# A change to a kernel

A Trainium2 kernel in raw Bass. Each change is traced through the code before it is run; then its result is given, and at the end why.

## The inputs

From the reference program:

~~~python
kernel_name = 'mk_conv_seq_d4_conv_nhwc512_r4_6b8c22'
~~~

The reference program's inputs, by name, type and shape:

~~~text
x: float32 [8, 16, 16, 128]
L0_conv_gn_gamma: float32 [128]
L0_conv_gn_beta: float32 [128]
L0_conv_wq: float32 [128, 128]
L0_conv_bq: float32 [128]
L0_conv_wk: float32 [128, 128]
L0_conv_bk: float32 [128]
L0_conv_wv: float32 [128, 128]
L0_conv_bv: float32 [128]
L1_conv_Wq: float32 [128, 16]
L1_conv_bq: float32 [16]
L1_conv_Wk: float32 [128, 16]
L1_conv_bk: float32 [16]
L1_conv_Wv: float32 [128, 128]
L1_conv_bv: float32 [128]
L1_conv_gamma: float32 [1]
L2_conv_Wb: float32 [128, 16]
L2_conv_Wc: float32 [128, 16]
L2_conv_Wd: float32 [128, 128]
L2_conv_gamma: float32 [1]
L3_conv_w_q: float32 [128, 128]
L3_conv_b_q: float32 [128]
L3_conv_w_k: float32 [128, 128]
L3_conv_b_k: float32 [128]
L3_conv_w_v: float32 [128, 128]
L3_conv_b_v: float32 [128]
L3_conv_w_o: float32 [128, 128]
L3_conv_b_o: float32 [128]
~~~

## The kernel

This version passes the check below. Parts that the changes do not touch are left out, as marked.

~~~python
import numpy as np
import concourse.bass as bass
from concourse import mybir
from contextlib import ExitStack
IMAGES, SIDE, C = 8, 16, 128
TOK = SIDE * SIDE
TILES = TOK // 128
GROUPS = 16
GN_EPS = 1e-3
DQK = C // 8
HEADS, DH = 8, 16
PSIDE = SIDE // 2
PTOK = PSIDE * PSIDE
# ... lines 14 to 22 stand in the diff
BIG = float(2 ** 100)
def constants():
    n = np.full(PSIDE, 3.0)
    n[-1] = 2.0
    f = {"ident": np.eye(128), "group_avg": np.kron(np.eye(GROUPS), np.full((C // GROUPS,) * 2, 0.5 * GROUPS / C)),
         "inv_count": np.broadcast_to((1.0 / np.outer(n, n)).reshape(1, PTOK), (128, PTOK))}
    left, right = np.zeros((128, 128)), np.zeros((128, TILES * STRIP))
    rows = np.kron(np.eye(STRIP // SIDE), np.ones((1, SIDE)))
    left[:MASK_ROWS - 1], left[MASK_ROWS - 1] = np.tile(rows, STRIPS), 1.0
    right[:MASK_ROWS - 1], right[MASK_ROWS - 1] = np.tile(rows, TILES) * BIG, -BIG
    b = {"mask_left": left, "mask_right": right}
    return {k: v.astype(np.float32) for k, v in f.items()}, {k: v.astype(np.float32) for k, v in b.items()}
def arrange(i):
    def column(v):
        out = np.zeros((128, 1), np.float32)
        out[:v.shape[0], 0] = v
# ... lines 39 to 65 stand in the diff
    ALU, ACT, AX = mybir.AluOpType, mybir.ActivationFunctionType, mybir.AxisListType
    x_v = x.rearrange("b (t a) w c -> (a w) b t c", t=TILES)
    out_v = out.rearrange("b (t a) w c -> b (a w) t c", t=TILES)
    ctx = ExitStack()
    with ctx:
        def sb(name, shape, dt=f32):
            return ctx.enter_context(nc.sbuf_tensor(name, shape, dt))
        def sem(name):
            return ctx.enter_context(nc.semaphore(name))
        CONST_F, CONST_B, W0, W12, W3 = range(5)
        packed = [sb(f"packed{n}", [128, ap.shape[1]], bf16 if n == CONST_B else f32) for n, (ap, _) in enumerate(packs)]
        part = {name: packed[n][:, a:b] for n, (_, where) in enumerate(packs) for name, (a, b) in where.items()}
        ident, group_avg, inv_count = part["ident"], part["group_avg"], part["inv_count"]
        mask_l, mask_r = part["mask_left"][0:MASK_ROWS, :], part["mask_right"][0:MASK_ROWS, :]
        x_all = sb("x_all", [128, IMAGES, TILES, C])
        x_in = [x_all[:, g] for g in range(IMAGES)]
        xT = [sb(f"xT{g}", [128, TOK]) for g in range(IMAGES)]
        qT = [sb(f"qT{g}", [128, 2, TOK]) for g in range(IMAGES)]
        v = [sb(f"v{g}", [128, TILES, C]) for g in range(IMAGES)]
        prob = [sb(f"prob{g}", [128, TILES, 512]) for g in range(IMAGES)]
        probT = [sb(f"probT{g}", [128, TILES, 512]) for g in range(IMAGES)]
        negmax = [sb(f"negmax{g}", [128, TILES, HEADS]) for g in range(IMAGES)]
        total = [sb(f"total{g}", [128, TILES]) for g in range(IMAGES)]
        inv = [sb(f"inv{g}", [128, TILES, HEADS]) for g in range(IMAGES)]
        stats = sb("stats", [128, IMAGES, 2, 3])
        means = sb("means", [128, IMAGES])
        spread = sb("spread", [128, IMAGES, 2])
        scale_gn, shift_gn = sb("scale_gn", [128, IMAGES]), sb("shift_gn", [128, IMAGES])
# ... lines 94 to 143 stand in the diff
        s_x = [sem(f"x_loaded{g}") for g in range(IMAGES)]
        s_y = sem("y_stored")
        s_warm, s_half, s_zero = sem("warm_up_set"), sem("half_set"), sem("zeros_set")
        s_gated, s_bias = sem("gates_applied"), sem("biases_scaled")
        s_norm, s_moments, s_rstd, s_factors, s_normed = (sem(n) for n in (
# ... lines 149 to 188 stand in the diff
                nc.gpsimd.tensor_tensor(var_gn[:, at], var_gn[:, at], neg_half[:, :], ALU.pow).then_inc(s_rstd, 1)
            pool.wait_ge(s_packed[W12], 16)
            pool.wait_ge(s_packed[W0], 16)
            for w, gate in (("w1v", "gamma1"), ("w2v", "gamma2")):
# ... lines 193 to 216 stand in the diff
                    nc.gpsimd.tensor_tensor(w[:, :, 0:PSIDE - 1], w[:, :, 0:PSIDE - 1], xi[:, :, 2::2], ALU.add)\
                        .then_inc(s_pool, 1)
                    pool.wait_ge(s_pool, first + 2)
                    nc.gpsimd.tensor_tensor(p, w[:, 0::2, :], w[:, 1::2, :], ALU.add).then_inc(s_pool, 1)
                    pool.wait_ge(s_pool, first + 3)
                    nc.gpsimd.tensor_tensor(p[:, 0:PSIDE - 1, :], p[:, 0:PSIDE - 1, :], w[:, 2::2, :], ALU.add).then_inc(s_pool, 1)
                    pool.wait_ge(s_pool, first + 4)
                    nc.gpsimd.tensor_tensor(p, p, view(inv_count, PSIDE), ALU.mult).then_inc(s_pool, 1)
        @block.scalar
        def _(act):
            act.dma_start(packed[CONST_F][:, :], packs[CONST_F][0]).then_inc(s_packed[CONST_F], 16)
            for g in range(2, IMAGES, 4):
                act.dma_start(x_all[:, g:g + 2], x_v[:, g:g + 2]).then_inc(s_x[g], 16)
            act.dma_start(packed[W12][:, :], packs[W12][0]).then_inc(s_packed[W12], 16)
            act.dma_start(packed[CONST_B][:, :], packs[CONST_B][0]).then_inc(s_packed[CONST_B], 16)
            act.dma_start(packed[W3][:, :], packs[W3][0]).then_inc(s_packed[W3], 16)
            def normalise(g):
                act.wait_ge(s_factors, 2 * (g // HALF + 1))
                raw = view(psum("xT", 0, g - g % 2)[:, :], 2)[:, g % 2, :] if g < HALF else xT[g][:, :]
                nc.scalar.activation(xT[g][:, :], raw, ACT.Identity, bias=shift_gn[:, g:g + 1], scale=scale_gn[:, g:g + 1])\
                    .then_inc(*(drained_by("xT", 0, g - 1) if g < HALF and g % 2 else (s_normed, 1)))
            def values(layer, g):
                wait_filled(act, "v", layer, g)
                nc.scalar.activation(v[g][:, :, :], view(psum("v", layer, g)[:, 0:TOK], TILES), ACT.Copy)\
                    .then_inc(*drained_by("v", layer, g))
            def queries_keys(layer, g):
                wait_filled(act, "qk", layer, g)
                for n in range(2 * 2):
                    to, ps = qT[g + n // 2][0:DQK, n % 2, :], psum("qk", layer, g)[STRIP * n:STRIP * n + DQK, 0:TOK]
                    if layer == 1:
                        last = nc.scalar.activation(to, ps, ACT.Relu, bias=part[("bq1", "bk1")[n % 2]][0:DQK])
                    else:
                        last = nc.scalar.activation(to, ps, ACT.Copy)
                last.then_inc(*drained_by("qk", layer, g))
            def exponentials(layer, g):
                keys = keys_of(layer)
                act.wait_ge(s_max, nth("scores", layer, g))
                for t in range(TILES):
# ... lines 255 to 281 stand in the diff
                wait_filled(act, "xT", 0, g)
                for n in range(2):
                    last = nc.scalar.activation(xT[g + n][:, :], view(psum("xT", 0, g)[:, :], 2)[:, n, :], ACT.Copy)
                last.then_inc(*drained_by("xT", 0, g))
            for step, layer, g in sequence:
                if step == "norm":
                    normalise(g)
                if step == "qk" and layer > 0:
# ... lines 290 to 327 stand in the diff
            def link(ins):
                ins.then_inc(s_norm, 1)
                steps[0] += 1
                dve.wait_ge(s_norm, steps[0])
            def moments(g):
                (wait_filled if g < HALF else wait_drained)(dve, "xT", 0, g - g % 2)
                raw = view(psum("xT", 0, g - g % 2)[:, :], 2)[:, g % 2, :] if g < HALF else xT[g][:, :]
                nc.vector.bn_stats(stats[:, g, :, :], raw).then_inc(s_moments, 1)
            def deviations(g):
                at = slice(g, g + HALF)
# ... lines 338 to 345 left out
                nc.vector.tensor_tensor(spread[:, at, :], spread[:, at, :], stats[:, at, :, 2], ALU.add)\
                    .then_inc(*drained_by("group mean", 0, g))
            def variances(g):
                at = slice(g, g + HALF)
                wait_filled(dve, "group var", 0, g)
                nc.vector.tensor_reduce(out=var_gn[:, at], in_=psum("group var", 0, g)[:, 0:2 * HALF].rearrange("p (g h) -> p g h", h=2),
                                        op=ALU.add, axis=AX.X).then_inc(*drained_by("group var", 0, g))
                dve.wait_ge(s_packed[W0], 16)
                link(nc.vector.tensor_scalar(means[:, at], means[:, at], -1.0, part["gn_gamma"], ALU.mult, ALU.mult))
            def factors(g):
                at = slice(g, g + HALF)
# ... lines 357 to 362 left out
                nc.vector.tensor_scalar(part["bq3"], part["bq3"], float(DH) ** -0.5, None, ALU.mult).then_inc(s_bias, 1)
# ... lines 364 to 369 left out
            def maxima(layer, g):
                wait_filled(dve, "scores", layer, g)
                nc.vector.tensor_reduce(out=negmax[g][:, :, 0], in_=view(psum("scores", layer, g)[:, 0:TILES * keys_of(layer)], TILES),
                                        op=ALU.max, axis=AX.X, negate=True).then_inc(s_max, 1)
            def scale_prob(layer, g):
                wait_drained(dve, "scores", layer, g)
                nc.vector.reciprocal(inv[g][:, :, 0], total[g][:, :]).then_inc(s_inv, 1)
                dve.wait_ge(s_inv, nth("scale", layer, g))
                p = prob[g][:, :, 0:TOK]
                nc.vector.tensor_tensor(p, p, inv[g][:, :, 0:1].broadcast_to([128, TILES, TOK]), ALU.mult).then_inc(s_scaled, 1)
            def turn_windows(g):
                wait_drained(dve, "scores", 1, g)
                nc.vector.reciprocal(inv[g][:, :, 0], total[g][:, :]).then_inc(s_turn, 1)
                dve.wait_ge(s_turn, TURN_STEPS * g + 1)
                p = prob[g][:, :, 0:STRIP]
                nc.vector.tensor_tensor(p, p, inv[g][:, :, 0:1].broadcast_to([128, TILES, STRIP]), ALU.mult).then_inc(s_turn, 1)
                dve.wait_ge(s_turn, TURN_STEPS * g + 2)
                dve.wait_ge(s_windows, g + 1)
                for s in range(STRIPS):
                    at = slice(STRIP * s, STRIP * s + STRIP)
                    last = nc.vector.transpose(windows[g][at, :, at], p[at])
                last.then_inc(s_turn, 1)
            def update(layer, g):
                wait_filled(dve, "o", layer, g)
                ps = psum("o", layer, g)[:, 0:TOK]
                if layer < 2:
                    last = nc.vector.scalar_tensor_tensor(out=xT[g][:, :], in0=ps, scalar=part[("bv0", "bv1")[layer]],
                                                          in1=xT[g][:, :], op0=ALU.add, op1=ALU.add)
# ... lines 398 to 420 stand in the diff
            moments(HALF)
            variances(0)
            moments(HALF + 1)
            moments(HALF + 2)
            factors(0)
            moments(HALF + 3)
            deviations(HALF)
            variances(HALF)
            factors(HALF)
            for step, layer, g in sequence:
                if step == "qk" and layer == 0:
# ... lines 432 to 475 stand in the diff
            def averages(kind, g, of):
                mm(begin(kind, 0, g)[:, 0:2 * HALF], group_avg, of, start=True, stop=True).then_inc(*filled_by(kind, 0, g))
            def image_ready(layer, g):
                if layer == 0 and g < HALF and g % 2:
                    wait_drained(pe, "xT", 0, g - 1)
                elif layer == 0:
                    pe.wait_ge(s_normed, g // 2 + 1 if g < HALF else g - HALF // 2 + 1)
                else:
                    wait_drained(pe, "o", layer - 1, g)
            def project(layer, g):
# ... lines 486 to 495 left out
                last.then_inc(*filled_by("qk", layer, g))
            def values(layer, g):
# ... lines 498 to 502 left out
            def score(layer, g):
# ... lines 504 to 508 left out
                for t in range(TILES):
                    at = slice(128 * t, 128 * t + 128)
                    if layer == 1:
                        for s in range(STRIPS):
                            rows = slice(128 * t + STRIP * s, 128 * t + STRIP * s + STRIP)
# ... lines 514 to 517 left out
                last.then_inc(*filled_by("scores", layer, g))
            def turn_prob(layer, g):
                ps = begin("probT", layer, g)
                pe.wait_ge(s_scaled, nth("scale", layer, g))
# ... lines 522 to 524 left out
                last.then_inc(*filled_by("probT", layer, g))
            def apply(layer, g):
# ... lines 527 to 529 left out
                else:
                    wait_drained(pe, "probT", layer, g)
                vals = v[g]
                ps = begin("o", layer, g)
                for k in range(TILES):
                    if layer == 1:
                        last = mm(ps[:, 128 * k:128 * k + 128], vals[:, k, :], windows[g][:, k, :],
                                  start=True, stop=True)
                    else:
# ... lines 539 to 606 stand in the diff
                ps = begin("xT", 0, g)
                for n in range(2 * TILES):
                    last = transpose(ps[:, 128 * n:128 * n + 128], x_in[g + n // TILES][:, n % TILES, :], ident)
                last.then_inc(*filled_by("xT", 0, g))
            def group_means(g):
                pe.wait_ge(s_moments, g + HALF)
# ... lines 613 to 623 left out
            pe.wait_ge(s_packed[CONST_F], 16)
# ... lines 625 to 636 left out
            pe.wait_ge(s_packed[W0], 16)
            for step, layer, g in sequence:
                if step == "qk":
                    project(layer, g)
                if step == "group var":
                    group_variances(g)
                if step == "v":
                    if layer == 1 and g == 0:
# ... lines 645 to 657 stand in the diff
                if step == "kv":
# ... lines 659 to 676 stand in the diff
    import numpy as _np
    import ml_dtypes as _mld
    import concourse.bacc as _bacc
    from concourse import mybir as _mybir
    from concourse.bass_utils import run_bass_kernel_spmd as _run
    nc = _bacc.Bacc("TRN2", target_bir_lowering=False, num_devices=1)
# ... lines 683 to 686 left out
    for n, group in enumerate(groups):
        where, at = {}, 0
# ... lines 689 to 695 left out
        packs.append((nc.dram_tensor(f"in_pack{n}_dram", a.shape, _mybir.dt.from_np(a.dtype), kind="ExternalInput").ap(), where))
# ... lines 697 to 701 left out
~~~

## The check

Each version is built for the chip and then run in the instruction-level simulator with its race detector on. The run must end, and the outputs must be finite and agree with the reference within bounds. A version can fail by a data race, a semaphore race, a deadlock, NaN or inf, wrong values, a read of memory that it has not written, or a refusal by the build. The simulator fills memory that was never written with NaN and refuses most reads of bytes that still belong to an earlier tile.

## Change 1, to the kernel above

~~~diff
--- before.py
+++ after.py
@@ -14,9 +14,11 @@
 HKEY = PTOK // HEADS
 KEYS = HKEY * HEADS
 STRIPS, STRIP = 4, 32
-HALVES = HEADS // STRIPS
-HTOK = TOK // HEADS
-PAIRS = HEADS // 2
+TWO = HEADS // STRIPS
+PAIR = 2
+HEADS2 = PAIR * HEADS
+PAIRS = IMAGES // 2
+FIRST_SCORES = 7
 BANKS = 8
 MASK_ROWS = STRIP // SIDE + 1
 HALF = IMAGES // 2
@@ -39,27 +41,19 @@
         return out
     def everywhere(v):
         return np.broadcast_to(v.reshape(1, -1), (128, v.size))
-    def strips(w):
-        out = np.zeros((w.shape[0], HEADS, STRIP), np.float32)
-        out[:, :, 0:DH] = w.reshape(-1, HEADS, DH)
-        return out.reshape(w.shape[0], HALVES * 128)
-    def pair(k, v):
-        both = np.stack([k.reshape(-1, HEADS, DH), v.reshape(-1, HEADS, DH)], axis=2)
-        return np.repeat(both[:, :, None], STRIPS, axis=2)
     def strip(w):
         return np.concatenate([w, np.zeros((w.shape[0], STRIP - w.shape[1]), np.float32)], axis=1)
-    bq3 = strips(i["L3_conv_b_q"].reshape(1, C)).reshape(HALVES, 128)
-    bkv3 = pair(i["L3_conv_b_k"], i["L3_conv_b_v"]).reshape(HEADS, 128).T
     return [
         {"w0q": i["L0_conv_wq"], "w0k": i["L0_conv_wk"], "w0v": i["L0_conv_wv"],
          "gn_gamma": column(i["L0_conv_gn_gamma"]), "gn_beta": column(i["L0_conv_gn_beta"]),
          "bq0": column(i["L0_conv_bq"]), "bk0": column(i["L0_conv_bk"]), "bv0": column(i["L0_conv_bv"]),
          "bq1": column(i["L1_conv_bq"]), "bk1": column(i["L1_conv_bk"]), "bv1": column(i["L1_conv_bv"]),
-         "gamma1": everywhere(i["L1_conv_gamma"]), "gamma2": everywhere(i["L2_conv_gamma"]), "bq3": bq3.T},
+         "gamma1": everywhere(i["L1_conv_gamma"]), "gamma2": everywhere(i["L2_conv_gamma"]),
+         "bq3": column(i["L3_conv_b_q"])},
         {"w1q": strip(i["L1_conv_Wq"]), "w1k": strip(i["L1_conv_Wk"]), "w1v": i["L1_conv_Wv"],
          "w2q": strip(i["L2_conv_Wb"]), "w2k": strip(i["L2_conv_Wc"]), "w2v": i["L2_conv_Wd"]},
-        {"w3q": strips(i["L3_conv_w_q"]), "w3o": i["L3_conv_w_o"], "bo3": column(i["L3_conv_b_o"]), "bkv3": bkv3,
-         "w3kv": pair(i["L3_conv_w_k"], i["L3_conv_w_v"]).reshape(128, HEADS * 128)},
+        {"w3q": i["L3_conv_w_q"], "w3k": i["L3_conv_w_k"], "w3v": i["L3_conv_w_v"], "w3o": i["L3_conv_w_o"],
+         "bk3": column(i["L3_conv_b_k"]), "bo3": column(i["L3_conv_b_o"]), "bv3": everywhere(i["L3_conv_b_v"])},
     ]
 def build(nc, x, packs, out):
     f32, bf16 = mybir.dt.float32, mybir.dt.bfloat16
@@ -94,50 +88,74 @@
         var_gn, neg_half = sb("var_gn", [128, IMAGES]), sb("neg_half", [128, HALF])
         warm, warm_up = sb("warm", [128, 1]), sb("warm_up", [128, TOK], bf16)
         poolT = [sb(f"poolT{i}", [128, 2, PSIDE, PSIDE]) for i in range(IMAGES // 2)]
-        kdiag = [sb(f"kdiag{i}", [128, STRIPS, 2 * HEADS * KEYS]) for i in range(IMAGES // 2)]
-        vdiag = [sb(f"vdiag{i}", [128, 2 * HEADS, 2, DH]) for i in range(IMAGES // 2)]
+        q3 = [sb(f"q3_{i}", [128, PAIR, TOK]) for i in range(PAIRS)]
+        kT = [sb(f"kT{i}", [128, PAIR * PTOK]) for i in range(PAIRS)]
+        vt = [sb(f"vt{i}", [128, C]) for i in range(PAIRS)]
+        kdiag = [sb(f"kdiag{i}", [128, TWO, HEADS, PAIR * PTOK]) for i in range(PAIRS)]
+        vdiag = sb("vdiag", [128, PAIRS, HEADS2, TWO, DH + 1])
+        inv3 = sb("inv_pv", [128, PAIRS, STRIPS, HEADS])
+        on = [sb(f"on{i}", [128, PAIR * TILES, C]) for i in range(PAIRS)]
+        oT = [sb(f"oT{i}", [128, PAIR * TILES, 128]) for i in range(PAIRS)]
+        k_dram = [nc.dram_tensor(f"k_rows{i}", (128, PAIR * PTOK), f32, kind="Internal").ap() for i in range(PAIRS)]
+        v_dram = [nc.dram_tensor(f"v_rows{i}", (PAIR * PTOK, C), f32, kind="Internal").ap() for i in range(PAIRS)]
         windows = [probT[g][:, 1, 0:TOK].rearrange("p (t q) -> p t q", t=TILES) for g in range(IMAGES)]
         poolW = [prob[g][:, 0, 0:SIDE * PSIDE].rearrange("p (h w) -> p h w", w=PSIDE) for g in range(IMAGES)]
-        oT, y, xb = [qT[g][:, 0, :] for g in range(IMAGES)], x_in, [qT[g][:, 1, :] for g in range(IMAGES)]
+        y, xb = x_in, [qT[g][:, 1, :] for g in range(IMAGES)]
         bank = [ctx.enter_context(nc.psum_tensor(f"bank{b}", [128, 512], f32)) for b in range(BANKS)]
         steps = [("norm", 0, 0), ("qk", 0, 4), ("v", 0, 3), ("scores", 0, 3), ("scale", 0, 2), ("probT", 0, 3), ("o", 0, 6)]
         steps += [("qk", 1, 1), ("v", 1, 1), ("scores", 1, 2), ("turn", 1, 2), ("o", 1, 2)]
         steps += [("qk", 2, 1), ("v", 2, 1), ("scores", 2, 3), ("scale", 2, 2), ("probT", 2, 2), ("o", 2, 2)]
-        steps += [("pool", 3, 1), ("kv", 3, 3), ("q", 3, 3), ("vd", 3, 1), ("scores3", 3, 1), ("share3", 3, 2), ("probT3", 3, 2),
-                  ("xb", 3, 1), ("pv", 3, 1), ("x", 3, 2), ("y", 3, 6)]
+        steps += [("pool", 3, 1)]
         due, start = [], 0
         for n, (kind, layer, distance) in enumerate(steps):
             start += distance
             for g in range(IMAGES):
-                if kind not in ("kv", "vd") and (kind, layer) not in (("qk", 1), ("qk", 2)):
+                if (kind, layer) not in (("qk", 1), ("qk", 2)):
                     due.append((start + g, -n, kind, layer, g))
                 elif g % 2:
                     due.append((start + g, -n, kind, layer, g - 1))
+        period = [("scores", 0), ("turn3", 1), ("copy3", 1), ("soft0", 0), ("pv2", 1), ("exp0", 0), ("share2", 1), ("q", -1), ("soft1", 0),
+                  ("pv3", 1), ("share3", 1), ("turn0", 0), ("copy0", 0), ("exp1", 0), ("kv", -2), ("values", -2), ("soft2", 0), ("o", 1), ("turn1", 0),
+                  ("exp2", 0), ("copy1", 0), ("y", 1), ("soft3", 0), ("out", 1), ("turn2", 0), ("exp3", 0),
+                  ("copy2", 0), ("xb", 0), ("pv0", 0), ("share0", 0), ("pv1", 0), ("share1", 0)]
+        for n, (kind, behind) in enumerate(period):
+            for p in range(PAIRS):
+                due.append((start + FIRST_SCORES + PAIR * (p + behind + n / len(period)), -n - len(steps), kind, 3, PAIR * p))
         sequence = [task[2:] for task in sorted(due)]
         sequence.insert(sequence.index(("qk", 1, 0)), ("setup", 1, 0))
         sequence.insert(sequence.index(("qk", 0, 1)), ("group var", 0, HALF))
         order = [("xT", 0, 0), ("xT", 0, 2)]
         order += [("xT", 0, 4), ("group mean", 0, 0), ("xT", 0, 6), ("group var", 0, 0)]
         order += [("group mean", 0, HALF)]
-        parts_of = {"kv": ("kv0", "kv1"), "scores3": ("scores0", "scores1"), "probT3": ("probT0", "probT1"),
-                    "norm": (), "scale": (), "turn": (), "pool": (), "setup": (), "xb": (), "share3": ()}
+        no_bank = {(kind, layer) for kind, layer, _ in steps if kind in ("norm", "scale", "turn", "pool")} | {("setup", 1)}
+        home = {**{f"scores{r}": r for r in range(STRIPS)}, "y": 0, "turn0": 4, "turn1": 5, "turn2": 4, "turn3": 5,
+                "pv0": 6, "pv1": 7, "pv2": 6, "pv3": 5, "q": 7, "kv": 7, "o": 6}
         for step, layer, g in sequence:
-            order += [(kind, layer, g) for kind in parts_of.get(step, (step,))]
-        place = {tile: n for n, tile in enumerate(order)}
+            if layer == 3:
+                parts = [f"scores{r}" for r in range(STRIPS)] if step == "scores" else [step] if step in home else []
+                order += [(kind, layer, g) for kind in parts]
+            elif (step, layer) not in no_bank:
+                order += [(step, layer, g)]
+        place, uses, ring = {}, [0] * BANKS, 0
+        for tile in order:
+            b = home[tile[0]] if tile[1] == 3 else ring % BANKS
+            ring += tile[1] < 3
+            uses[b] += 1
+            place[tile] = b, uses[b]
         filled = [sem(f"filled{b}") for b in range(BANKS)]
         drained = [sem(f"drained{b}") for b in range(BANKS)]
         def psum(kind, layer, g=0):
-            return bank[place[kind, layer, g] % BANKS]
+            return bank[place[kind, layer, g][0]]
         def filled_by(kind, layer, g=0):
-            return filled[place[kind, layer, g] % BANKS], 1
+            return filled[place[kind, layer, g][0]], 1
         def drained_by(kind, layer, g=0):
-            return drained[place[kind, layer, g] % BANKS], 1
-        def count(kind, layer, g=0):
-            return place[kind, layer, g] // BANKS + 1
+            return drained[place[kind, layer, g][0]], 1
         def wait_filled(eng, kind, layer, g=0):
-            eng.wait_ge(filled[place[kind, layer, g] % BANKS], count(kind, layer, g))
+            b, n = place[kind, layer, g]
+            eng.wait_ge(filled[b], n)
         def wait_drained(eng, kind, layer, g=0):
-            eng.wait_ge(drained[place[kind, layer, g] % BANKS], count(kind, layer, g))
+            b, n = place[kind, layer, g]
+            eng.wait_ge(drained[b], n)
         def view(ap, n):
             return ap.rearrange("p (n f) -> p n f", n=n)
         s_packed = [sem(f"packed_loaded{n}") for n in range(len(packs))]
@@ -149,40 +167,63 @@
             "norm_step", "channel_moments", "inverse_deviations", "norm_factors", "x_normed"))
         s_windows, s_turn = sem("windows_cleared"), sem("window_step")
         s_max, s_inv, s_scaled = (sem(n) for n in ("max_ready", "inv_ready", "prob_scaled"))
-        s_strips_act = sem("kdiag_strips_by_scalar")
         s_pool, s_xb = sem("pool_step"), sem("output_bias_added")
-        s_strips, s_max3, s_exp3, s_inv3, s_share3 = (sem(n) for n in (
-            "kdiag_strips_by_vector", "max3_ready", "exp3_ready", "inv3_step", "prob3_scaled"))
+        s_key_rows, s_val_rows = sem("key_channels_ready"), sem("value_tokens_ready")
+        s_rows_out = [sem(f"rows_in_dram{i}") for i in range(PAIRS)]
+        s_keys, s_vals = [sem(f"keys_placed{i}") for i in range(PAIRS)], [sem(f"values_placed{i}") for i in range(PAIRS)]
+        s_max3, s_exp3, s_inv3 = (sem(n) for n in ("max3_ready", "exp3_ready", "inv3_ready"))
         def nth(step, layer, g):
-            return [(s, l, n) for s, l, n in sequence if s == step].index((step, layer, g)) + 1
+            return [(s, l, n) for s, l, n in sequence if s == step and l < 3].index((step, layer, g)) + 1
         def keys_of(layer):
             return STRIP if layer == 1 else TOK
-        def kv_strip(g, k, b):
-            at, half = slice(STRIP * b, STRIP * b + STRIP), HEADS // 2
-            to = kdiag[g // 2][at, b, :].rearrange("p (j c m) -> p c j m", c=HEADS, m=HKEY)[:, half * k:half * k + half, :, :]
-            return to, prob[g + k][at, 1, :].rearrange("p (c j m) -> p c j m", c=half, m=HKEY)
+        units = [(step, g) for step, layer, g in sequence if layer == 3]
+        def unit(kind, g, r):
+            return [(s[:-1], n, int(s[-1])) for s, n in units if s[:-1] == kind and s[-1].isdigit()].index((kind, g, r)) + 1
+        def prob3(g, r):
+            return prob[g + r // 2][:, r % 2, :]
+        def probT3(g, r):
+            return probT[g + r // 2][:, r % 2, :]
         POOL_STEPS, TURN_STEPS = 5, 3
-        DVE_STRIPS = 1
-        EARLY, LATE = 2, 2
         block = ctx.enter_context(nc.Block())
-        def clear_kdiag(eng, g):
-            at = slice(g % 2 * HEADS * KEYS, (g % 2 + 1) * HEADS * KEYS)
-            eng.memset(kdiag[g // 2][:, :, at], 0.0).then_inc(s_zero, 1)
         @block.sync
         def _(sp):
             for g in range(0, IMAGES, 4):
                 sp.dma_start(x_all[:, g:g + 2], x_v[:, g:g + 2]).then_inc(s_x[g], 16)
             sp.dma_start(packed[W0][:, :], packs[W0][0]).then_inc(s_packed[W0], 16)
-            for g in range(IMAGES):
-                wait_drained(sp, "y", 3, g)
-                sp.dma_start(out_v[g], y[g][:, :, :]).then_inc(s_y, 16)
+            for step, layer, g in sequence:
+                if step == "kv":
+                    i = g // PAIR
+                    sp.wait_ge(s_key_rows, i + 1)
+                    sp.dma_start(k_dram[i], kT[i][:, :]).then_inc(s_rows_out[i], 16)
+                if step == "values":
+                    i = g // PAIR
+                    sp.wait_ge(s_val_rows, i + 1)
+                    sp.dma_start(v_dram[i], vt[i][:, :]).then_inc(s_rows_out[i], 16)
+                    if i == 0:
+                        sp.wait_ge(s_zero, PAIRS + 1 + TWO)
+                    sp.wait_ge(s_rows_out[i], 32)
+                    rows = k_dram[i].rearrange("(c e) n -> e c n", e=DH)
+                    for c in range(HEADS):
+                        sp.dma_start(kdiag[i][DH * c:DH * c + DH, c % TWO, :, :], rows).then_inc(s_keys[i], 16)
+                    rows = v_dram[i].rearrange("(j m) (c e) -> (m c) j e", m=HEADS, e=DH)
+                    for x in range(TWO):
+                        sp.dma_start(vdiag[KEYS * x:KEYS * x + KEYS, i, :, x, 0:DH], rows).then_inc(s_vals[i], 16)
+                if step == "out":
+                    wait_drained(sp, "y", 3, g)
+                    for k in range(PAIR):
+                        sp.dma_start(out_v[g + k], y[g + k][:, :, :]).then_inc(s_y, 16)
             sp.wait_ge(s_y, 16 * IMAGES)
         @block.gpsimd
         def _(pool):
             nc.gpsimd.memset(neg_half[:, :], -0.5).then_inc(s_half, 1)
             pool.wait_ge(s_half, 1)
-            for g in range(EARLY, IMAGES - LATE):
-                clear_kdiag(nc.gpsimd, g)
+            for i in range(PAIRS):
+                nc.gpsimd.memset(kdiag[i][:, :, :, :], 0.0).then_inc(s_zero, 1)
+            nc.gpsimd.memset(vdiag[:, :, :, :, :], 0.0).then_inc(s_zero, 1)
+            pool.wait_ge(s_zero, PAIRS + 1)
+            for x in range(TWO):
+                nc.gpsimd.memset(vdiag[KEYS * x:KEYS * x + KEYS, :, :, x, DH:], 1.0).then_inc(s_zero, 1)
+                pool.wait_ge(s_zero, PAIRS + 2 + x)
             for n in range(2):
                 wait_drained(pool, "group var", 0, n * HALF)
                 at = slice(n * HALF, (n + 1) * HALF)
@@ -193,24 +234,14 @@
                 nc.gpsimd.tensor_scalar(part[w], part[w], part[gate], None, ALU.mult).then_inc(s_gated, 1)
             for g in range(IMAGES):
                 nc.gpsimd.memset(windows[g], 0.0).then_inc(s_windows, 1)
-            for late in range(IMAGES - LATE, IMAGES):
-                clear_kdiag(nc.gpsimd, late)
-            for i in range(IMAGES // 2):
-                nc.gpsimd.memset(vdiag[i][:, :, :, :], 0.0).then_inc(s_zero, 1)
             for step, layer, g in sequence:
-                if step == "share3":
-                    pool.wait_ge(s_inv3, 2 * (g + 1))
-                    for t in range(TILES):
-                        p = view(prob[g][:, t, :], HEADS)
-                        nc.gpsimd.tensor_tensor(p, p, inv[g][:, t, :].unsqueeze(2).broadcast_to([128, HEADS, KEYS]), ALU.mult)\
-                            .then_inc(s_share3, 1)
                 if step == "xb":
-                    wait_filled(pool, "scores1", 3, g)
-                    nc.gpsimd.tensor_scalar(xb[g], xT[g][:, :], part["bo3"], None, ALU.add).then_inc(s_xb, 1)
+                    for k in range(PAIR):
+                        nc.gpsimd.tensor_scalar(xb[g + k], xT[g + k][:, :], part["bo3"], None, ALU.add).then_inc(s_xb, 1)
                 if step == "pool":
                     wait_drained(pool, "o", 2, g)
                     xi = xT[g][:, :].rearrange("p (h w) -> p h w", w=SIDE)
-                    w, p = poolW[g], poolT[g // 2][:, g % 2, :, :]
+                    w, p = poolW[g], poolT[g // PAIR][:, g % PAIR, :, :]
                     first = g * POOL_STEPS
                     nc.gpsimd.tensor_tensor(w[:, :, :], xi[:, :, 0::2], xi[:, :, 1::2], ALU.add).then_inc(s_pool, 1)
                     pool.wait_ge(s_pool, first + 1)
@@ -255,27 +286,24 @@
                     last = nc.scalar.activation(prob[g][:, t, 0:keys], psum("scores", layer, g)[:, keys * t:keys * t + keys],
                                                 ACT.Exp, bias=negmax[g][:, t, 0:1], accum_out=total[g][:, t:t + 1])
                 last.then_inc(*drained_by("scores", layer, g))
-            def kv_strips(g):
-                for k in range(2):
-                    wait_drained(act, f"kv{k}", 3, g)
-                    for b in range(DVE_STRIPS, STRIPS):
-                        last = nc.scalar.activation(*kv_strip(g, k, b), ACT.Copy)
-                last.then_inc(s_strips_act, 1)
             def queries3(g):
                 wait_filled(act, "q", 3, g)
-                for a in range(HALVES):
-                    last = nc.scalar.activation(qT[g][:, a, :], psum("q", 3, g)[:, TOK * a:TOK * a + TOK], ACT.Identity,
-                                                bias=part["bq3"][:, a:a + 1], scale=float(DH) ** -0.5)
-                last.then_inc(*drained_by("q", 3, g))
-            def values3(g):
-                wait_filled(act, "vd", 3, g)
-                ps = psum("vd", 3, g)[:, 0:2 * PAIRS * STRIP].rearrange("p (i e) -> p i e", e=STRIP)
-                vd = vdiag[g // 2][:, :, :, :].rearrange("p (i two) c e -> p i two c e", two=2)
-                for c2 in range(2):
-                    for odd in range(2):
-                        last = nc.scalar.activation(vd[KEYS * c2:KEYS * c2 + KEYS, :, odd, c2, :],
-                                                    ps[KEYS * odd:KEYS * odd + KEYS, :, DH:], ACT.Copy)
-                last.then_inc(*drained_by("vd", 3, g))
+                nc.scalar.activation(q3[g // PAIR][:, :, :], view(psum("q", 3, g)[:, :], PAIR), ACT.Identity, bias=part["bq3"],
+                                     scale=float(DH) ** -0.5).then_inc(*drained_by("q", 3, g))
+            def keys3(g):
+                wait_filled(act, "kv", 3, g)
+                nc.scalar.activation(kT[g // PAIR][:, :], psum("kv", 3, g)[:, 0:PAIR * PTOK], ACT.Identity, bias=part["bk3"])\
+                    .then_inc(s_key_rows, 1)
+            def exponential3(g, r):
+                wait_drained(act, f"scores{r}", 3, g)
+                nc.scalar.activation(prob3(g, r), prob3(g, r), ACT.Exp).then_inc(s_exp3, 1)
+            def copy3(g, r):
+                wait_filled(act, f"turn{r}", 3, g)
+                nc.scalar.activation(probT3(g, r), psum(f"turn{r}", 3, g)[:, :], ACT.Copy).then_inc(*drained_by(f"turn{r}", 3, g))
+            def outputs3(g):
+                wait_filled(act, "o", 3, g)
+                nc.scalar.activation(oT[g // PAIR][:, :, :], view(psum("o", 3, g)[:, :], PAIR * TILES), ACT.Copy)\
+                    .then_inc(*drained_by("o", 3, g))
             act.wait_ge(s_packed[CONST_F], 16)
             nc.scalar.activation(warm[:, :], ident[:, 0:1], ACT.Exp)
             for g in range(HALF, IMAGES, 2):
@@ -290,38 +318,30 @@
                     queries_keys(layer, g)
                 if step == "v":
                     values(layer, g)
-                if step == "scores":
+                if step == "scores" and layer < 3:
                     exponentials(layer, g)
                 if step == "probT":
                     wait_filled(act, "probT", layer, g)
                     keys = TILES * keys_of(layer)
                     nc.scalar.activation(probT[g][:, 0, 0:keys], psum("probT", layer, g)[:, 0:keys], ACT.Copy)\
                         .then_inc(*drained_by("probT", layer, g))
-                if step == "kv":
-                    if g == 0:
-                        act.wait_ge(s_zero, IMAGES + IMAGES // 2)
-                    kv_strips(g)
                 if step == "q":
                     if g == 0:
                         act.wait_ge(s_bias, 2)
                     queries3(g)
-                if step == "vd":
-                    values3(g)
-                if step == "scores3":
-                    for t in range(TILES):
-                        wait_drained(act, f"scores{t}", 3, g)
-                        nc.scalar.activation(prob[g][:, t, :], prob[g][:, t, :], ACT.Exp).then_inc(s_exp3, 1)
-                if step == "probT3":
-                    for t in range(TILES):
-                        wait_filled(act, f"probT{t}", 3, g)
-                        nc.scalar.activation(probT[g][:, t, :], psum(f"probT{t}", 3, g)[:, :], ACT.Copy)\
-                            .then_inc(*drained_by(f"probT{t}", 3, g))
-                if step == "x":
-                    wait_filled(act, "x", 3, g)
-                    nc.scalar.activation(y[g], view(psum("x", 3, g)[:, 0:TOK], TILES), ACT.Copy).then_inc(*drained_by("x", 3, g))
-                if step == "pv":
-                    wait_filled(act, "pv", 3, g)
-                    nc.scalar.activation(oT[g], psum("pv", 3, g)[:, 0:TOK], ACT.Copy).then_inc(*drained_by("pv", 3, g))
+                if step == "kv":
+                    keys3(g)
+                for r in range(STRIPS):
+                    if step == f"exp{r}":
+                        exponential3(g, r)
+                    if step == f"copy{r}":
+                        copy3(g, r)
+                if step == "o" and layer == 3:
+                    outputs3(g)
+                if step == "out":
+                    wait_filled(act, "y", 3, g)
+                    nc.scalar.activation(x_all[:, g:g + PAIR].rearrange("p i t c -> p (i t c)"), psum("y", 3, g)[:, :], ACT.Copy)\
+                        .then_inc(*drained_by("y", 3, g))
         @block.vector
         def _(dve):
             steps = [0]
@@ -398,23 +418,30 @@
                 else:
                     last = nc.vector.tensor_tensor(xT[g][:, :], ps, xT[g][:, :], ALU.add)
                 last.then_inc(*drained_by("o", layer, g))
-            def scores3(g, t):
-                wait_filled(dve, f"scores{t}", 3, g)
-                s3 = view(psum(f"scores{t}", 3, g)[:, :], HEADS)
-                nc.vector.tensor_reduce(out=negmax[g][:, t, :], in_=s3, op=ALU.max, axis=AX.X, negate=True).then_inc(s_max3, 1)
-                dve.wait_ge(s_max3, TILES * g + t + 1)
-                nc.vector.tensor_tensor(view(prob[g][:, t, :], HEADS), s3,
-                                        negmax[g][:, t, :].unsqueeze(2).broadcast_to([128, HEADS, KEYS]), ALU.add)\
-                    .then_inc(*drained_by(f"scores{t}", 3, g))
-            def sums3(g):
-                dve.wait_ge(s_exp3, TILES * (g + 1))
-                nc.vector.tensor_reduce(out=inv[g][:, :, :], in_=prob[g][:, :, :].rearrange("p t (c m) -> p t c m", c=HEADS),
-                                        op=ALU.add, axis=AX.X).then_inc(s_inv3, 1)
-                dve.wait_ge(s_inv3, 2 * g + 1)
-                nc.vector.reciprocal(inv[g][:, :, :], inv[g][:, :, :]).then_inc(s_inv3, 1)
+            def soft3(g, r):
+                wait_filled(dve, f"scores{r}", 3, g)
+                s3, i = view(psum(f"scores{r}", 3, g)[:, :], HEADS), g // PAIR
+                nc.vector.tensor_reduce(out=negmax[g + r // 2][:, r % 2, :], in_=s3, op=ALU.max, axis=AX.X, negate=True).then_inc(s_max3, 1)
+                dve.wait_ge(s_max3, unit("soft", g, r))
+                nc.vector.tensor_tensor(view(prob3(g, r), HEADS), s3,
+                                        negmax[g + r // 2][:, r % 2, :].unsqueeze(2).broadcast_to([128, HEADS, KEYS]), ALU.add)\
+                    .then_inc(*drained_by(f"scores{r}", 3, g))
+            def share3(g, r):
+                i = g // PAIR
+                wait_filled(dve, f"pv{r}", 3, g)
+                ps = view(psum(f"pv{r}", 3, g)[:, 0:HEADS * (DH + 1)], HEADS)
+                nc.vector.reciprocal(inv3[:, i, r, :], ps[:, :, DH]).then_inc(s_inv3, 1)
+                dve.wait_ge(s_inv3, unit("share", g, r))
+                to = on[i][:, :, TWO * DH * r:TWO * DH * r + TWO * DH].rearrange("p n (x e) -> p n x e", x=TWO)
+                nc.vector.tensor_tensor(to, ps[:, :, 0:DH].rearrange("p (n x) e -> p n x e", x=TWO),
+                                        inv3[:, i, r, :].rearrange("p (n x) -> p n x", x=TWO).unsqueeze(3)
+                                        .broadcast_to([128, PAIR * TILES, TWO, DH]), ALU.mult).then_inc(*drained_by(f"pv{r}", 3, g))
+            def values3(g):
+                wait_filled(dve, "kv", 3, g)
+                dve.wait_ge(s_key_rows, g // PAIR + 1)
+                nc.vector.tensor_tensor(vt[g // PAIR][:, :], psum("kv", 3, g)[:, PAIR * PTOK:PAIR * PTOK + C], part["bv3"], ALU.add)\
+                    .then_inc(*drained_by("kv", 3, g))
             nc.vector.memset(warm_up[:, :], 0.0).then_inc(s_warm, 1)
-            for g in range(EARLY):
-                clear_kdiag(nc.vector, g)
             for g in range(HALF):
                 moments(g)
             deviations(0)
@@ -432,44 +459,26 @@
                     queries_keys0(g)
                 if step == "setup":
                     prepare()
-                if step == "scores":
+                if step == "scores" and layer < 3:
                     maxima(layer, g)
                 if step == "scale":
                     scale_prob(layer, g)
                 if step == "turn":
                     turn_windows(g)
-                if step == "o":
+                if step == "o" and layer < 3:
                     update(layer, g)
-                if step == "kv":
-                    if g == 0:
-                        dve.wait_ge(s_packed[W3], 16)
-                        dve.wait_ge(s_zero, IMAGES + IMAGES // 2)
-                    half = HEADS // 2
-                    for k in range(2):
-                        wait_filled(dve, f"kv{k}", 3, g)
-                        bias = part["bkv3"][:, half * k:half * k + half].unsqueeze(2).broadcast_to([128, half, 2 * PTOK])
-                        nc.vector.tensor_tensor(view(prob[g + k][:, 1, :], half), view(psum(f"kv{k}", 3, g)[:, :], half), bias,
-                                                ALU.add).then_inc(*drained_by(f"kv{k}", 3, g))
-                    for k in range(2):
-                        wait_drained(dve, f"kv{k}", 3, g)
-                        for b in range(DVE_STRIPS):
-                            last = nc.vector.tensor_copy(*kv_strip(g, k, b))
-                    last.then_inc(s_strips, 1)
-                if step == "scores3":
-                    for t in range(TILES):
-                        scores3(g, t)
-                if step == "share3":
-                    sums3(g)
-                if step == "y":
-                    wait_filled(dve, "y", 3, g)
-                    wait_drained(dve, "x", 3, g)
-                    nc.vector.tensor_tensor(y[g], view(psum("y", 3, g)[:, 0:TOK], TILES), y[g], ALU.add)\
-                        .then_inc(*drained_by("y", 3, g))
+                for r in range(STRIPS):
+                    if step == f"soft{r}":
+                        soft3(g, r)
+                    if step == f"share{r}":
+                        share3(g, r)
+                if step == "values":
+                    values3(g)
         @block.tensor
         def _(pe):
             mm, transpose = nc.tensor.matmul, nc.tensor.transpose
             def begin(kind, layer, g=0):
-                b, n = place[kind, layer, g] % BANKS, count(kind, layer, g)
+                b, n = place[kind, layer, g]
                 if n > 1:
                     pe.wait_ge(drained[b], n - 1)
                 return bank[b]
@@ -539,68 +548,65 @@
                         last = mm(ps[:, 0:TOK], vals[:, k, :], probT[g][:, 0, TOK * k:TOK * k + TOK], start=k == 0, stop=k == TILES - 1)
                 last.then_inc(*filled_by("o", layer, g))
             def keys_values3(g):
-                pe.wait_ge(s_pool, (g + 2) * POOL_STEPS)
-                half = HEADS // 2
-                for k in range(2):
-                    ps = begin(f"kv{k}", 3, g)
-                    for c in range(half * k, half * k + half):
-                        at = 128 * (c % half)
-                        last = mm(ps[:, at:at + 2 * PTOK], part["w3kv"][:, 128 * c:128 * c + 128],
-                                  poolT[g // 2][:, :, :, :].rearrange("p i h w -> p (i h w)"), start=True, stop=True)
-                    last.then_inc(*filled_by(f"kv{k}", 3, g))
+                pe.wait_ge(s_pool, (g + PAIR) * POOL_STEPS)
+                ps, pooled = begin("kv", 3, g), poolT[g // PAIR][:, :, :, :].rearrange("p i h w -> p (i h w)")
+                mm(ps[:, 0:PAIR * PTOK], part["w3k"], pooled, start=True, stop=True)
+                mm(ps[:, PAIR * PTOK:PAIR * PTOK + C], pooled, part["w3v"], start=True, stop=True).then_inc(*filled_by("kv", 3, g))
             def queries3(g):
                 ps = begin("q", 3, g)
-                for a in range(HALVES):
-                    last = mm(ps[:, TOK * a:TOK * a + TOK], part["w3q"][:, 128 * a:128 * a + 128], xT[g][:, :], start=True, stop=True)
+                for k in range(PAIR):
+                    wait_drained(pe, "o", 2, g + k)
+                    last = mm(ps[:, TOK * k:TOK * k + TOK], part["w3q"], xT[g + k][:, :], start=True, stop=True)
                 last.then_inc(*filled_by("q", 3, g))
-            def turn_values3(g):
-                pe.wait_ge(s_strips, g // 2 + 1)
-                ps = begin("vd", 3, g)
-                for i in range(2 * PAIRS):
-                    last = transpose(ps[:, STRIP * i:STRIP * i + STRIP], kdiag[g // 2][0:STRIP, 0, 128 * i:128 * i + 128],
-                                     ident[0:STRIP, 0:STRIP])
-                last.then_inc(*filled_by("vd", 3, g))
-            def score3(g, t):
+            def scores3(g):
                 wait_drained(pe, "q", 3, g)
-                pe.wait_ge(s_strips, g // 2 + 1)
-                pe.wait_ge(s_strips_act, g // 2 + 1)
-                ps = begin(f"scores{t}", 3, g)
-                for a in range(HALVES):
-                    for s in range(STRIPS):
-                        j = STRIPS * t + s
-                        key = KEYS * (HEADS * (g % 2) + j)
-                        last = mm(view(ps[STRIP * s:STRIP * s + STRIP, TOK * a:TOK * a + TOK], STRIPS),
-                                  qT[g][:, a, HTOK * j:HTOK * j + HTOK], kdiag[g // 2][:, :, key:key + KEYS], start=True, stop=True)
-                last.then_inc(*filled_by(f"scores{t}", 3, g))
-            def turn_prob3(g, t):
-                pe.wait_ge(s_share3, TILES * g + t + 1)
-                ps = begin(f"probT{t}", 3, g)
-                for p in range(PAIRS):
-                    last = transpose(ps[:, 128 * p:128 * p + 128], prob[g][:, t, 128 * p:128 * p + 128], ident)
-                last.then_inc(*filled_by(f"probT{t}", 3, g))
-            def apply3(g):
-                wait_drained(pe, "vd", 3, g - g % 2)
-                ps = begin("pv", 3, g)
-                for t in range(TILES):
-                    wait_drained(pe, f"probT{t}", 3, g)
-                    for p in range(PAIRS):
-                        for s in range(STRIPS):
-                            at, j = HTOK * (STRIPS * t + s), STRIPS * t + s
-                            last = mm(ps[STRIP * p:STRIP * p + STRIP, at:at + HTOK],
-                                      vdiag[g // 2][:, HEADS * (g % 2) + j, :, :].rearrange("p c e -> p (c e)"),
-                                      probT[g][:, t, 128 * p + STRIP * s:128 * p + STRIP * s + STRIP], start=True, stop=True)
-                last.then_inc(*filled_by("pv", 3, g))
-            def turn_back(g):
-                pe.wait_ge(s_xb, g + 1)
-                ps = begin("x", 3, g)
-                for t in range(TILES):
-                    last = transpose(ps[:, C * t:C * t + C], xb[g][:, 128 * t:128 * t + 128], ident)
-                last.then_inc(*filled_by("x", 3, g))
+                pe.wait_ge(s_keys[g // PAIR], 16 * HEADS)
+                banks = [begin(f"scores{r}", 3, g) for r in range(STRIPS)]
+                for n in range(PAIR * TILES):
+                    for u in range(STRIPS):
+                        for r in range(STRIPS):
+                            at, tok = slice(STRIP * r, STRIP * r + STRIP), HKEY * (STRIPS * n + u)
+                            to = banks[r][STRIP * u:STRIP * u + STRIP, TWO * KEYS * n:TWO * KEYS * n + TWO * KEYS]
+                            last = mm(to.rearrange("p (x m c) -> p x m c", x=TWO, m=HKEY),
+                                      q3[g // PAIR][at, n // TILES, 128 * (n % TILES) + STRIP * u:128 * (n % TILES) + STRIP * u + STRIP],
+                                      kdiag[g // PAIR][at, :, :, tok:tok + HKEY].rearrange("p x c m -> p x m c"), start=True, stop=True)
+                            if n == PAIR * TILES - 1 and u == STRIPS - 1:
+                                last.then_inc(*filled_by(f"scores{r}", 3, g))
+            def turn_prob3(g, r):
+                pe.wait_ge(s_exp3, unit("exp", g, r))
+                ps = begin(f"turn{r}", 3, g)
+                for n in range(PAIR * TILES):
+                    last = transpose(ps[:, 128 * n:128 * n + 128], prob3(g, r)[:, 128 * n:128 * n + 128], ident)
+                last.then_inc(*filled_by(f"turn{r}", 3, g))
+            def apply3(g, r):
+                wait_drained(pe, f"turn{r}", 3, g)
+                if r == 0:
+                    pe.wait_ge(s_vals[g // PAIR], 16 * TWO)
+                ps = begin(f"pv{r}", 3, g)
+                wide = TWO * (DH + 1)
+                for n in range(PAIR * TILES):
+                    for u in range(STRIPS):
+                        last = mm(ps[STRIP * u:STRIP * u + STRIP, wide * n:wide * n + wide],
+                                  probT3(g, r)[:, 128 * n + STRIP * u:128 * n + STRIP * u + STRIP],
+                                  vdiag[:, g // PAIR, STRIPS * n + u, :, :].rearrange("p x e -> p (x e)"), start=True, stop=True)
+                last.then_inc(*filled_by(f"pv{r}", 3, g))
+            def turn_outputs3(g):
+                for r in range(STRIPS):
+                    wait_drained(pe, f"pv{r}", 3, g)
+                ps = begin("o", 3, g)
+                for n in range(PAIR * TILES):
+                    last = transpose(ps[:, 128 * n:128 * n + 128], on[g // PAIR][:, n, :], ident)
+                last.then_inc(*filled_by("o", 3, g))
             def out3(g):
-                wait_drained(pe, "pv", 3, g)
+                pe.wait_ge(s_xb, g + PAIR)
                 ps = begin("y", 3, g)
-                for t in range(TILES):
-                    last = mm(ps[:, C * t:C * t + C], oT[g][:, 128 * t:128 * t + 128], part["w3o"], start=True, stop=True)
+                for k in range(PAIR):
+                    for t in range(TILES):
+                        at = TOK * k + C * t
+                        mm(ps[:, at:at + C], xb[g + k][:, 128 * t:128 * t + 128], ident, start=True, stop=False, skip_group_check=True)
+                wait_drained(pe, "o", 3, g)
+                for n in range(PAIR * TILES):
+                    last = mm(ps[:, C * n:C * n + C], oT[g // PAIR][:, n, :], part["w3o"], start=False, stop=True, skip_group_check=True)
                 last.then_inc(*filled_by("y", 3, g))
             def turn_images(g):
                 pe.wait_ge(s_x[g], 16)
@@ -645,13 +651,13 @@
                         pe.wait_ge(s_packed[W12], 16)
                         pe.wait_ge(s_gated, 2)
                     values(layer, g)
-                if step == "scores":
+                if step == "scores" and layer < 3:
                     if layer == 1 and g == 0:
                         pe.wait_ge(s_packed[CONST_B], 16)
                     score(layer, g)
                 if step == "probT":
                     turn_prob(layer, g)
-                if step == "o":
+                if step == "o" and layer < 3:
                     apply(layer, g)
                 if step in ("q", "kv") and g == 0:
                     pe.wait_ge(s_packed[W3], 16)
@@ -659,18 +665,15 @@
                     keys_values3(g)
                 if step == "q":
                     queries3(g)
-                if step == "vd":
-                    turn_values3(g)
-                if step == "scores3":
-                    for t in range(TILES):
-                        score3(g, t)
-                if step == "probT3":
-                    for t in range(TILES):
-                        turn_prob3(g, t)
-                if step == "pv":
-                    apply3(g)
-                if step == "x":
-                    turn_back(g)
+                if step == "scores" and layer == 3:
+                    scores3(g)
+                for r in range(STRIPS):
+                    if step == f"turn{r}":
+                        turn_prob3(g, r)
+                    if step == f"pv{r}":
+                        apply3(g, r)
+                if step == "o" and layer == 3:
+                    turn_outputs3(g)
                 if step == "y":
                     out3(g)
 def kernel(**inputs):
~~~

### Trace

1. The diff, in order.
   - Constants: TWO=2, PAIR=2, HEADS2=16, PAIRS=4, FIRST_SCORES=7.
   - Packs: plain w3q/w3k/w3v/w3o, bk3, bo3, broadcast bv3; bq3 is one column.
   - SBUF: q3, kT, vt, kdiag, vdiag, inv3, on, oT; DRAM k_dram, v_dram.
   - Schedule: a 32-entry `period`; layer-3 tiles get fixed banks (`home`), earlier layers stay on a ring; `place` holds (bank, use).
   - Semaphores: s_key_rows, s_val_rows, s_rows_out, s_keys, s_vals, s_max3/s_exp3/s_inv3; s_strips* and s_share3 go.
   - SP: DRAM round trip and pair stores. Pool: clears, ones, xb. ACT: queries, keys, exp, copies, final copy. DVE: soft3, share3, values3. PE: all layer-3 matmuls, with a seeded accumulation in `out3`.

2. Space. Old kdiag was 4 x 16 KiB and old vdiag 4 x 2 KiB, 72 KiB in all. New kdiag is 4 x (2·8·128·4)=32 KiB, vdiag 8.5, q3 8, kT 2, vt 2, inv3 0.5, on 8, oT 8: about 69 KiB. The weight packs shrink as well, so space is no obstacle.

3. Are bank uses in issue order and free of a cycle? Period P runs scores(P), turn3, copy3 (P-1), soft0(P), pv2, exp0, share2, q(P+1), soft1, pv3, share3, turn0(P), copy0, ... Bank 5: turn3 is drained by copy3 before pv3; pv3 by share3 before turn1. Bank 6: pv2/share2, then o(P-1) drained in its own step, then pv0. Bank 7: pv1/share1, q drained in its step, kv drained at `values`, the next entry. Bank 4: turn0/copy0, turn2/copy2. Bank 0: scores0/soft0, y/out, next scores0. The `qk`, `v`, `scores`, `probT` and `o` ring tiles drain within their own steps. Every awaited drain stands earlier in the sequence that all engines follow, so no cycle appears.

4. First trips. `kv` for pair 0 is due at start+7+2(-2+14/32)=start+3.875. It waits s_pool>=10; pool(0) and pool(1) are due at start and start+1. Pair 3's kv is at start+9.875 and needs pool(7) at start+7. q(0) is at start+5.44 and waits both `o` drains. These are satisfiable.

5. Pool `xb` reads bo3 from pack W3 with no wait of its own. Who orders it? xb(0) is due at start+8.69, after pool(7), which waits the drain of ("o",2,7). PE issues that `o` at start+6, after its kv(0) step at start+3.875 executed `pe.wait_ge(s_packed[W3], 16)`. The chain W3, PE matmul, DVE drain, Pool covers bo3, the xT read and the reuse of qT[:,1].

6. Clears against DMA. s_zero gets 4 for kdiag, 1 for vdiag, 2 for the ones: 7. SP waits `PAIRS + 1 + TWO` = 7 before writing kdiag or vdiag. The ones memset waits 5 first. No race over the zeros.

7. DRAM round trip. Both row stores increment s_rows_out[i], and SP waits the full 32 before the reads. The Trainium skill's DMA page says only the full count proves landing, and this waits for both. s_keys gets 8x16=128 = `16 * HEADS`; s_vals 2x16=32. kdiag destination [16,8,128] matches "e c n"; vdiag destination [64,16,16] matches "(m c) j e", where m stride 128 = 8·16 lets (m c) merge.

8. Score shapes. Lhs is q3 [32,32]; rhs is [32,2,8,8]=128 columns; output is bank r, rows 32u, columns 128n. Row tile r writes only bank r, so different row tiles never share a bank. For n=2,u=0: image 1, tokens 0..31, tok=64, the start of the second image's keys. For n=3,u=3: tok=120. Correct.

9. Softmax chain. soft3 waits filled, reduces, waits s_max3 at its unit number, adds and drains. exp waits that drain. PE turn waits s_exp3 at its unit. prob half 0 was poolW; the s_pool wait inside kv covers both images before scores can fill. Transposed rows are 64x+8m+c, matching vdiag rows. Column 16 of each 17 carries the sum. The pv view of 136 columns is (n,x) x 17, and `on` receives channel 32r+16x+e. Closed.

10. kv bank readers: ACT reads and raises s_key_rows; DVE waits it, reads columns 128..255 and drains. bq3 scaling is awaited through s_bias 2. bk3 and bv3 follow PE's W3 wait through the filled bank.

11. Output. `out3` seeds bank 0: for k, t, `at = TOK * k + C * t`, so columns 0, 128, 256, 384, each `mm(..., ident, start=True, stop=False, skip_group_check=True)`. Afterwards `mm(ps[:, C * n:...], oT..., w3o, start=False, stop=True, ...)` must add to all four. Do the seeds' written-bits survive? The Trainium skill's PSUM page says a first matmul clears the bits over the whole 2 KiB bank on the quadrants it writes, not merely its own columns.
   - Seed at 0: bits set on 0..127.
   - Seed at 128: all bits cleared, then 128..255 set.
   - Seed at 256: cleared, 256..383 set.
   - Seed at 384: cleared, 384..511 set.
   
   All outputs cover 128 partitions, so no quadrant escapes. The projection with start=False then meets clear bits for n=0,1,2 and overwrites; only n=3 adds.

12. Consequence: both token tiles of the even image and the first tile of the odd image come out as attention times w3o alone, without xT+bo3. Only the odd image's second tile is right. ACT copies bank 0 unchanged into x_all, and nothing later adds xb. `skip_group_check=True` turns off a check, not the clearing. The lost residual is the whole trunk activation, far above tolerance, and all numbers remain finite.

13. Remaining places. s_xb reaches g+2 before the seeds. s_y totals 8x16=128 = `16 * IMAGES`. The ACT write of x_all follows the early loads and transposes. Vector operands take at most one PSUM input each.

14. Weighing. No race or deadlock was found on the printed lines, and the NaN routes are closed by the zero clears. The certain fault on every schedule is the repeated `start=True` in one bank within an open accumulation. The forecast is a run that ends with finite outputs missing the residual in three of every four token tiles.

Verdict before the run: it gives wrong values (chance of passing: 6 in 100).

### Result

The version deadlocked.

~~~text
DeadlockException: Deadlock detected!
simulate(): machine quiescent with 21 timeline(s) still parked — deadlock:
  core 0 I-1674: parked on SemWait { wait: SyncWait { sync_type: semaphore, id: 153, ant_name: Some("keys_placed0"), wait_mode: sem_ge_imm, wait_value: Some(128), wait_reg: None }, receive_overhead_ns: 12 }
  core 0 I-2455: parked on SemWait { wait: SyncWait { sync_type: semaphore, id: 96, ant_name: Some("barrier_Pool_Activation_PE_DVE_SP_gather"), wait_mode: sem_ge_imm, wait_value: Some(4), wait_reg: None }, receive_overhead_ns: 8 }
  core 0 I-479: parked on SemWait { wait: SyncWait { sync_type: semaphore, id: 108, ant_name: Some("drained0"), wait_mode: sem_ge_imm, wait_value: Some(15), wait_reg: None }, receive_overhead_ns: 8 }
[cut]
~~~

## Trying a fix

PE is parked in `scores3(0)` on `keys_placed0` >= 128, eight DMAs of 16. ACT's `exponential3(0, 0)` waits `drained0` >= 15: 112 ring tiles give bank 0 fourteen uses, and scores0 is the fifteenth. The gather wait is likely Pool, finished. The list is cut, so SP's line is missing. Before issuing those DMAs, SP runs `sp.wait_ge(s_val_rows, i + 1)`, but no printed line raises `s_val_rows`: the change's `values3` raises only the kv drain. That drain already marks `vt` written, so SP can wait for it; later increments of bank 7 follow it. No other printed new semaphore lacks its increment. Step 11's separate fault would show next: each seed clears the bank's bits, so each seed must be followed directly by its projection.

~~~diff
--- before.py
+++ after.py
@@ -169,5 +169,5 @@
         s_max, s_inv, s_scaled = (sem(n) for n in ("max_ready", "inv_ready", "prob_scaled"))
         s_pool, s_xb = sem("pool_step"), sem("output_bias_added")
-        s_key_rows, s_val_rows = sem("key_channels_ready"), sem("value_tokens_ready")
+        s_key_rows = sem("key_channels_ready")
         s_rows_out = [sem(f"rows_in_dram{i}") for i in range(PAIRS)]
         s_keys, s_vals = [sem(f"keys_placed{i}") for i in range(PAIRS)], [sem(f"values_placed{i}") for i in range(PAIRS)]
@@ -198,5 +198,5 @@
                 if step == "values":
                     i = g // PAIR
-                    sp.wait_ge(s_val_rows, i + 1)
+                    wait_drained(sp, "kv", 3, g)
                     sp.dma_start(v_dram[i], vt[i][:, :]).then_inc(s_rows_out[i], 16)
                     if i == 0:
@@ -601,10 +601,8 @@
                 pe.wait_ge(s_xb, g + PAIR)
                 ps = begin("y", 3, g)
-                for k in range(PAIR):
-                    for t in range(TILES):
-                        at = TOK * k + C * t
-                        mm(ps[:, at:at + C], xb[g + k][:, 128 * t:128 * t + 128], ident, start=True, stop=False, skip_group_check=True)
                 wait_drained(pe, "o", 3, g)
                 for n in range(PAIR * TILES):
+                    k, t = n // TILES, n % TILES
+                    mm(ps[:, C * n:C * n + C], xb[g + k][:, 128 * t:128 * t + 128], ident, start=True, stop=False, skip_group_check=True)
                     last = mm(ps[:, C * n:C * n + C], oT[g // PAIR][:, n, :], part["w3o"], start=False, stop=True, skip_group_check=True)
                 last.then_inc(*filled_by("y", 3, g))
~~~

SP now waits for a drain that DVE raises after writing `vt`, so both row stores and the key and value DMAs can start. In `out3` each projection adds before another seed clears the bits; a finished group's data survives. The new wait on `o` precedes the seeds and closes no cycle, since ACT raises it in an earlier step. The layer-3 layouts, never yet run to the end, remain the main risk. Chance of passing: 77 in 100.

The patched version passed the check.

The run confirms that the patched version ends with right values; it was not run on a chip. The patch cures the fault: SP's new wait follows DVE's write of `vt`. The first two hunks were not run without the `out3` hunk, so "would show next" rests on the PSUM rule. The `o` wait is not new: the `out3` hunk moves the seeds behind it, so they can no longer overlap ACT's copy to `oT`. That a seed "must be followed directly by its projection" is too strict. By the PSUM page, with `start=True` on the first seed alone, the later seeds find their bits clear and overwrite, and every projection then adds, so the seeds could stay before the `o` wait. That form was not run.

## Why change 1 failed

The rule comes from the code: a wait ends only if an instruction raises that same semaphore, and an increment of another one does not serve it. Before the change, keys and values reached their places without a DRAM round trip, so SP had no such wait. A chip would hang too (not run); the Trainium skill's page on hangs lists an unsatisfiable semaphore wait as a cause.

The trace in hindsight. Step 1 lists `s_val_rows`, and no later step returns to it. Step 7 is where it failed: it accepts that "Both row stores increment s_rows_out[i]" without reading the wait in front of the second store. Step 10 reads `values3` and sees only the drain, without asking which instruction serves SP. Step 3's claim of no cycle covered bank drains alone, and step 14's "No race or deadlock was found" rested on that.

The fault in steps 11 and 12 holds by the PSUM page: the four seeds clear each other's bits. It was never reached, because PE stops before any `out3`, and no run showed it alone. The patched version lacks it: each seed is followed at once by its own `start=False` matmul. Ranking it first was the error, since the hang comes before any output.

To carry over. When a change adds waits or takes away increments, pair every wait on the semaphores concerned with the increments of that same semaphore and count them, before weighing values.
